# A change to a kernel

A Trainium2 kernel in raw Bass. Each change is traced through the code before it is run; then its result is given, and at the end why.

## The inputs

From the reference program:

~~~python
kernel_name = 'mk_xattn_ffn_d2_seqx_r8_a9daf9'
~~~

The reference program's inputs, by name, type and shape:

~~~text
x: float32 [4, 256, 256]
ctx_512: float32 [4, 256, 64]
L0_xattn_W: float32 [1, 128]
L0_xattn_b: float32 [1]
L0_ffn_gate_weight: float32 [8, 256]
L0_ffn_gate_up_weights: float32 [8, 352, 256]
L0_ffn_down_weights: float32 [8, 256, 176]
L0_ffn_shared_gate_up: float32 [704, 256]
L0_ffn_shared_down: float32 [256, 352]
L1_xattn_Wq: float32 [64, 64]
L1_xattn_Wk: float32 [64, 64]
L1_xattn_gamma_raw: float32 []
L1_ffn_gate_weight: float32 [64, 256]
L1_ffn_w_gate: float32 [64, 256, 96]
L1_ffn_w_up: float32 [64, 256, 96]
L1_ffn_w_down: float32 [64, 96, 256]
~~~

## The kernel

This version passes the check below. Parts that the changes do not touch are left out, as marked.

~~~python
from contextlib import ExitStack
import concourse.bass as bass
from concourse import mybir
F32 = mybir.dt.float32
F32R = mybir.dt.float32r
I32 = mybir.dt.int32
ALU = mybir.AluOpType
ACT = mybir.ActivationFunctionType
AX = mybir.AxisListType
P = 128
B, N, H = 4, 256, 256
D = 64
TILES = B * N // P
TPB = N // P
KH = H // P
# ... lines 16 to 23 left out
GU = KH * 2 * P
BANKS = 4
AHEAD = 3
HIDS = 5
TOPK = 76
ROUNDS8 = -(-TOPK // 8)
HEADS = 4
# ... lines 31 to 37 stand in the diff
RING = 4
UN = 2 * RING
NI = E1 // UN
SENT_LEVEL = 16 * TPB
HX = H + K1 + 1
PAIRS = E1 // 2
# ... lines 44 to 50 left out
class Steps:
    def __init__(self, eng, sem, base=0):
        self.eng, self.sem, self.base, self.n = eng, sem, base, 0
    def add(self, ins):
        ins.then_inc(self.sem, 1)
        self.n += 1
    def wait(self):
        self.eng.wait_ge(self.sem, self.base + self.n)
    def link(self, *ins):
        for i in ins:
            self.add(i)
        self.wait()
def build(nc, ctxT_d, xp_d, small_d, qk_d, gu_d, dn_d, w1_d, wd_d, out):
    es = ExitStack()
    with es:
        def sb(name, shape, dt=F32, scope=es):
            return scope.enter_context(nc.sbuf_tensor(name, shape, dt))
        def sem(name):
            return es.enter_context(nc.semaphore(name))
        xs_dram = nc.dram_tensor("slots_in", [E1 * CAP, HX], F32, kind="Internal").ap()
        fill = xs_dram.rearrange("(a p q) h -> a p (q h)", p=P, q=8)
        FILLS = fill.shape[0]
        z_dram = nc.dram_tensor("levels_out", [K1 * B * N, H], F32, kind="Internal").ap()
        z_level = z_dram.rearrange("(a p q) h -> a p (q h)", a=K1, p=P)
        ident = sb("ident", [P, P])
        ones = sb("ones", [P, P])
        before = sb("before", [P, P])
        iota64 = sb("iota64", [P, E1])
        neg_half = sb("neg_half", [P, TILES])
        x1 = sb("x1", [P, TILES, H])
        small = sb("small", [P, KH * E0 + KH * E1 + 2])
        gate0T = small[:, 0:KH * E0].rearrange("p (k e) -> p k e", k=KH)
        gate1T = small[:, KH * E0:KH * (E0 + E1)].rearrange("p (k e) -> p k e", k=KH)
        gam0 = small[:, KH * (E0 + E1):KH * (E0 + E1) + 1]
        b_in = small[:, KH * (E0 + E1) + 1:KH * (E0 + E1) + 2]
# ... lines 86 to 92 left out
        ring = sb("ring", [P, RING * (4 * KH * F1 + 2 * H)])
# ... lines 94 to 97 left out
        w_gu, w_lo = two_kinds("w_gu", [P, NCH, KH, 2, P])
        w_hi = sb("w_hi", [P, NCH, KH, 2, P], F32R)
        w_dn = sb("w_dn", [P, NCH, H])
# ... lines 101 to 106 left out
        xn, xnT_lo = two_kinds("xn", [P, TILES, H])
        gath2, xnT_hi = two_kinds("gath2", [P, TILES, H])
        xnT_lo, xnT_hi = [v[:, :, :].rearrange("p (b k) n -> p b k n", k=KH) for v in (xnT_lo, xnT_hi)]
# ... lines 110 to 116 left out
        combT = sb("combT", [P, B * N])
        sim = sb("sim", [P, TILES, N])
        sim_t = sb("sim_t", [P, TILES, N])
        simw = sb("simw", [P, TPB, N])
        v8 = sb("v8", [P, B, TPB, 8])
        AS = sb("AS", [P, 2 * TPB, N])
        A, S = AS[:, 0:TPB, :], AS[:, TPB:2 * TPB, :]
        silu = sb("silu", [P, BANKS, N])
        silu_c = sb("silu_c", [P, BANKS, N])
        hid = sb("hid", [P, HIDS, N])
        x2 = sb("x2", [P, TPB, H])
# ... lines 128 to 131 left out
        x3 = sb("x3", [P, TILES, H])
        adj = x3
        xnT = x3[:, :, :].rearrange("p (b k) n -> p b k n", k=KH)
        rows3 = sb("rows3", [P, TILES, HX])
        xn3_all = rows3[:, :, 0:H]
        xn3T = sb("xn3T", [P, KH, N])
# ... lines 138 to 143 left out
        key_i = sb("key_i", [P, TPB, K1], I32)
        exp_i = sb("exp_i", [P, TPB, K1], I32)
        ovf = sb("ovf", [P, TPB, K1])
        slf = sb("slf", [P, TPB, K1])
        slot = sb("slot", [P, TILES, K1], I32)
        junk = comb_x[:, :, :, :].rearrange("p t e q -> p (t e q)").rearrange("p (n e) -> p n e", e=E1)
        zeros = sb("zeros", [P, 8 * HX])[:, :]
        gath5 = zeros[:, 0:TILES * H].rearrange("p (t h) -> p t h", t=TILES)
        flat_ring = ring[:, :]
        W1, WD = RING * 4 * KH * F1, RING * 2 * H
        def w1_pair(a):
# ... lines 155 to 166 stand in the diff
        hid1 = flat_dn[0:F1, 6 * CAP:8 * CAP].rearrange("p (n s) -> p n s", n=2)
        rank_all = sb("rank_all", [P, TILES, K1])
        exp_all = sb("exp_all", [P, TILES, K1])
        top_all = sb("top_all", [P, TILES, K1])
        exp_j = sb("exp_j", [P, 1, K1])
        lg_j = sb("lg_j", [P, 1, E1])
# ... lines 173 to 180 left out
        level_hits = sb("level_hits", [1, RING, K1])
        level_count = sb("level_count", [1, RING])
        sends = sb("sends", [1, 2, RING], I32)
        level_row = sb("level_row", [1, K1], I32)
        stores = sb("stores", [1, 2, K1], I32)
# ... lines 186 to 189 left out
        gath += [flat_ring[:, i * TILES * H:(i + 1) * TILES * H].rearrange("p (t h) -> p t h", t=TILES)
# ... lines 191 to 194 left out
        more = sb("more", [P, 1], I32)
        flat_xn3 = rows3[:, :, :].rearrange("p t h -> p (t h)")
        ctxT, qT = flat_xn3[0:D, 0:B * N], flat_xn3[0:D, B * N:2 * B * N]
        kT = AS[0:D, :, :].rearrange("p t n -> p (t n)")
        flat_hi = w_hi[:, :, :, :, :].rearrange("p c k g f -> p (c k g f)")
        W2, X2 = 2 * 4 * KH * F1, 2 * KH * CAP
        w1_hi, w1_lo = [flat_hi[:, n * W2:(n + 1) * W2].rearrange("p (a f) -> p a f", a=2) for n in range(2)]
        xsT_hi, xsT_lo = [flat_hi[:, 2 * W2 + n * X2:2 * W2 + (n + 1) * X2]
                          .rearrange("p (n k s) -> p n k s", n=2, k=KH) for n in range(2)]
        bank = [es.enter_context(nc.psum_tensor(f"bank{i}", [P, 512], F32)) for i in range(8)]
# ... lines 205 to 210 stand in the diff
        def comb_cols(b):
            if b in (0, 3):
                return bank[5][:, N:2 * N]
            return bank[6][:, (b - 1) * N:b * N]
        consts = sem("consts")
        ld_ctx = sem("ld_ctx")
# ... lines 217 to 233 left out
        var_ready = sem("var_ready")
        rsq_ready = sem("rsq_ready")
# ... lines 236 to 279 left out
        ld_w1 = [sem(f"ld_w1_{i}") for i in range(RING)]
        ld_xs = [sem(f"ld_xs_{i}") for i in range(RING)]
        st_z = [sem(f"st_z_{i}") for i in range(2)]
        z_row_ready = sem("z_row_ready")
        place_steps = sem("place_steps")
        places_ready = sem("places_ready")
        xs_tr = sem("xs_tr")
        xsT_high = sem("xsT_high")
        xsT_ready = sem("xsT_ready")
        w1_high = sem("w1_high")
        w1_ready = sem("w1_ready")
        gu1_done = sem("gu1_done")
        silu1_ready = sem("silu1_ready")
# ... lines 293 to 298 stand in the diff
        chosen_counted = sem("chosen_counted")
        more_ready = sem("more_ready")
        plan_steps = sem("plan_steps")
        acc_steps = sem("acc_steps")
        pick_steps = sem("pick_steps")
# ... lines 304 to 316 left out
        def gu_part(c):
            return [i for i, (c0, c1) in enumerate(GU_PARTS) if c0 <= c < c1][0]
# ... lines 319 to 321 left out
        def _(sp):
            def dma(dst, src, s):
                return sp.dma_start(dst, src).then_inc(s, 16)
            dma(ctxT[:, :], ctxT_d, ld_ctx)
            for b in range(B):
                dma(x1[:, b * TPB:(b + 1) * TPB, :].rearrange("p t h -> p (t h)"), xp_d[b], ld_x[b])
            for i, (c0, c1) in enumerate(GU_PARTS):
                dma(w_gu[:, c0:c1, :, :, :].rearrange("p c k g f -> p c (k g f)"),
                    gu_d[c0:c1].rearrange("c p f -> p c f"), ld_gu[i])
                if i == 0:
                    dma(w_dn[:, :, :].rearrange("p c h -> p (c h)"), dn_d, ld_dn)
            def load_weights(p, a):
                dma(w1_pair(a), w1_d[bass.ds(p, 1)].rearrange("a q f -> (a q) f"), ld_w1[a])
                dma(wd_sb[:, a, :, :].rearrange("p n h -> p (n h)"),
                    wd_d[bass.ds(p, 1)].rearrange("a f h -> (a f) h"), ld_w1[a])
            sp.wait_ge(zeros_ready, 2)
            for a in range(FILLS):
                dma(fill[a], zeros, zero_fill)
            for a in range(RING):
# ... lines 341 to 352 stand in the diff
                        load_rows(a, a)
                if isinstance(r, int):
                    for p in range(E1 // 2 - RING):
                        sp.wait_ge(y1_done, 2 * p + 2)
                        load_rows(p + RING, p % RING)
                        load_weights(p + RING, p % RING)
                    return
                with sp.Fori(0, NI - 1) as i:
                    for a in range(RING):
                        sp.wait_ge(y1_done, r * E1 + UN * i + 2 * a + 2)
                        load_rows(RING * (i + 1) + a, a)
                        load_weights(RING * (i + 1) + a, a)
            def load_level(lv, lands):
                to = gath[lv][:, :, :].rearrange("p t h -> p (t h)")
                if lv < K1 - 1:
                    dma(to, z_level[lv], lands[lv])
                else:
                    part = TILES * H // 4
                    for n in range(4):
                        dma(to[:, n * part:(n + 1) * part], z_level[lv][:, n * part:(n + 1) * part], ld_z_last[n])
# ... lines 373 to 379 stand in the diff
                    if lv == LATE:
                        sp.wait_ge(y1_done, E1)
# ... lines 382 to 388 stand in the diff
                with sp.Fori(0, TILES) as j:
                    sp.wait_ge(acc_done, r * TILES + j + 1)
                    dma(out_tile[bass.ds(j, 1)].rearrange("a p h -> (a p) h"),
                        x3[:, bass.ds(j, 1), :].rearrange("p a h -> p (a h)"), out_done)
            sp.wait_ge(hid_ready, B * NCH)
            sp.wait_ge(sent, 16 * (TILES - TPB) * K1)
            sp.wait_ge(sends_ready, 2)
            for a in range(RING):
                need = [sp.value_load(sends[0:1, n, a:a + 1], min_val=SENT_LEVEL, max_val=SENT_LEVEL * K1 // 2)
                        for n in range(2)]
                for n in range(2):
                    sp.wait_ge(sent_last[n], need[n])
                load_rows(a, a)
            for n in range(2):
                sp.wait_ge(sent_last[n], SENT_LEVEL * K1 // 2)
# ... lines 404 to 406 left out
            sp.wait_ge(out_done, 16 * TILES)
            sp.wait_ge(more_ready, 1)
            again = sp.value_load(more[0:1, 0:1], min_val=0, max_val=1)
            with sp.If(again):
                with sp.Fori(1, MORE) as r:
                    sp.wait_ge(y1_done, r * E1)
                    for a in range(RING):
                        load_weights(a, a)
                    sp.wait_ge(sent_more, r * 16 * TILES * K1)
# ... lines 416 to 418 left out
                sp.wait_ge(out_done, MORE * 16 * TILES)
        @block.gpsimd
        def _(pool):
            pool.memset(idle[:, :], 0.0).then_inc(pool_steps, 1)
            pool.memset(neg_half[:, :], -0.5).then_inc(pool_steps, 1)
            pool.memset(ident[:, :], 0.0).then_inc(pool_steps, 1)
            pool.memset(before[:, :], 1.0).then_inc(pool_steps, 1)
            pool.iota(iota64[:, :], pattern=[[1, E1]], base=0, channel_multiplier=0,
                      allow_small_or_imprecise_dtypes=True).then_inc(consts, 1)
            pool.memset(ones[:, :], 1.0).then_inc(consts, 1)
            pool.wait_ge(pool_steps, 4)
            pool.affine_select(out=ident[:, :], in_=ident[:, :], compare_op=ALU.not_equal, fill=1.0, base=0,
                               pattern=[[-1, P]], channel_multiplier=1).then_inc(consts, 1)
            pool.affine_select(out=before[:, :], in_=before[:, :], compare_op=ALU.is_gt, fill=0.0, base=0,
                               pattern=[[1, P]], channel_multiplier=-1).then_inc(consts, 1)
            for h in range(2):
                pool.memset(zeros[:, h * 4 * HX:(h + 1) * 4 * HX], 0.0).then_inc(zeros_ready, 1)
# ... lines 436 to 438 left out
            def scaled(g):
                b, c = divmod(g, NCH)
                pool.wait_ge(silu_ready, g + 1)
                pool.tensor_tensor(silu_c[:, g % BANKS, :], silu[:, g % BANKS, :], combT[:, b * N:(b + 1) * N],
                                   ALU.mult).then_inc(scaled_ready, 1)
            def scatter(j, k, signal):
                pool.indirect_dma_start(xs_dram, bass.IndirectOffsetOnAxis(ap=slot[:, j, k:k + 1], axis=0),
                                        rows3[:, j, :], None, bounds_check=E1 * CAP - 1,
                                        oob_is_err=False).then_inc(signal, 16)
# ... lines 448 to 465 left out
                weights_low0(c)
            done = 0
            for b in range(B):
                if b == 1:
                    pool.wait_ge(zero_fill, 16 * FILLS)
# ... lines 471 to 476 stand in the diff
                            pool.wait_ge(combT_ready, 1)
                        if b == 1 and c == NSH:
                            pool.wait_ge(combT_ready, 3)
                        scaled(b * NCH + c)
                    if b == 0 and NSH <= c < NSH + NCH - 8:
# ... lines 482 to 484 left out
                    if b > 0 and c == 13:
                        pool.wait_ge(slot_ready, b)
                        pool.wait_ge(places_ready, 1)
# ... lines 488 to 505 left out
            for lv in range(K1):
                if lv >= 2:
                    pool.wait_ge(sent_last[lv % 2], lv // 2 * SENT_LEVEL)
                for t in range(TPB):
                    scatter(q * TPB + t, K1 - 1 - lv, sent_last[lv % 2])
# ... lines 511 to 513 left out
            def until(s, n, again):
                if again:
                    pool.sem_clear(idled)
                pool.wait_ge(s, n)
                if again:
                    idle_step()
# ... lines 520 to 531 stand in the diff
            pool.wait_ge(more_ready, 1)
            again = pool.value_load(more[0:1, 0:1], min_val=0, max_val=1)
            with pool.If(again):
                with pool.Fori(1, MORE) as r:
                    with pool.Fori(0, TILES) as j:
                        pool.sem_clear(idled)
                        pool.wait_ge(staged, 2 * ((r - 1) * TILES + j + 1))
                        idle_step()
                        for k in range(K1):
                            pool.indirect_dma_start(xs_dram, bass.IndirectOffsetOnAxis(ap=slot[:, 0, k:k + 1], axis=0),
                                                    stage[:, 0, :], None, bounds_check=E1 * CAP - 1,
                                                    oob_is_err=False).then_inc(sent_more, 16)
                    with pool.Fori(0, NI) as i:
                        for a in range(RING):
                            scatter_pair(r, i, a)
        @block.tensor
        def _(pe):
            pe.wait_ge(ld_qk, 16)
            pe.wait_ge(ld_ctx, 16)
            for j in range(TILES):
                i = pe.matmul(bank[4][:, j:j + 1], ctxT[:, j * P:(j + 1) * P], w_i, start=True, stop=True)
            i.then_inc(si_done, 1)
            for h in range(2):
                pe.matmul(bank[h][:, :], wj_b, ctxT[:, h * 512:(h + 1) * 512], start=True, stop=True)\
                    .then_inc(z_ready, 1)
            def queries_keys(h):
                if h == 1:
                    pe.wait_ge(qkT_ready, 2)
                for n in (1, 0):
                    pe.matmul(bank[6 if n else 3][0:D, :], wqkT[:, n, :], ctxT[:, h * 512:(h + 1) * 512],
                              start=True, stop=True).then_inc(qk_done, 1)
            def similarity(b):
# ... lines 564 to 568 left out
                for t in range(TPB):
                    j = b * TPB + t
                    i = pe.matmul(sim_bank[b][:, t * N:(t + 1) * N], qT[:, j * P:(j + 1) * P],
                                  kT[:, b * N:(b + 1) * N], start=True, stop=True)
                i.then_inc(sim_done, 1)
            def turn_xn(b):
# ... lines 575 to 579 left out
                for k in range(KH):
                    for t in range(TPB):
                        i = pe.transpose(xnT_bank[b][:, k * N + t * P:k * N + (t + 1) * P],
                                         xn[:, b * TPB + t, k * P:(k + 1) * P], ident[:, :])
                i.then_inc(xn_tr, 1)
            def logits0(b):
                pe.wait_ge(xnT_ready, b + 1)
                for t in range(TPB):
                    j = b * TPB + t
                    for k in range(KH):
                        i = pe.matmul(lg0_bank[:, j * E0:(j + 1) * E0], xnT[:, b, k, t * P:(t + 1) * P], gate0T[:, k, :],
                                      start=(k == 0), stop=(k == KH - 1))
                i.then_inc(lg0_done, 1)
            def turn_comb(b):
                for t in range(TPB):
                    i = pe.transpose(comb_cols(b)[:, t * P:(t + 1) * P],
                                     comb_x[:, b * TPB + t, :, :].rearrange("p e q -> p (e q)"), ident[:, :])
                i.then_inc(comb_tr, 1)
            def gate_up(g):
# ... lines 599 to 606 left out
                for gu in range(2):
                    for k in range(KH):
                        o = gu_bank[g % BANKS][0:m, gu * N:(gu + 1) * N]
# ... lines 610 to 612 left out
                        i = pe.matmul(o, low, xnT_hi[:, b, k, :], start=False, stop=(k == KH - 1))
                i.then_inc(gu_done, 1)
            def down(g):
# ... lines 616 to 622 left out
                for t in range(TPB):
                    i = pe.matmul(y_bank[b % 2][:, t * H:(t + 1) * H], hid[0:m, g % HIDS, t * P:(t + 1) * P],
# ... lines 625 to 627 left out
            def turn_xn3(q):
                pe.wait_ge(xn3_ready, TPB * (q + 1))
                for k in range(KH):
                    for t in range(TPB):
                        i = pe.transpose(bank[6][:, k * N + t * P:k * N + (t + 1) * P],
                                         xn3_all[:, q * TPB + t, k * P:(k + 1) * P], ident[:, :])
                i.then_inc(xn3_tr, 1)
            def logits1(q):
                pe.wait_ge(xn3T_ready, q + 1)
                for t in range(TPB):
                    for k in range(KH):
                        i = pe.matmul(bank[5][:, t * E1:(t + 1) * E1], xn3T[:, k, t * P:(t + 1) * P],
                                      gate1T[:, k, :], start=(k == 0), stop=(k == KH - 1))
                i.then_inc(lg1_done, 1)
            def ranks(q):
                pe.wait_ge(chosen_ready, q + 1)
                for t in range(TPB):
                    o = bank[5][:, (2 + t) * E1:(3 + t) * E1]
# ... lines 646 to 650 left out
            def turn_A(b):
# ... lines 652 to 654 left out
                for r in range(TPB):
                    for c in range(TPB):
                        i = pe.transpose(bank[6][:, c * N + r * P:c * N + (r + 1) * P],
                                         A[:, r, c * P:(c + 1) * P], ident[:, :])
# ... lines 659 to 713 left out
            pe.transpose(level_bank[0:2 * K1, P:2 * P], levels[:, :], ident[:, :]).then_inc(levels_tr, 1)
            pe.wait_ge(level_max_ready, 1)
            pe.matmul(level_bank[0:1, 2 * P:2 * P + 2 * K1], level_max[:, :], ident[0:2 * K1, 0:2 * K1],
                      start=True, stop=True).then_inc(level_row_done, 1)
            pe.wait_ge(chosen_counted, 1)
            pe.matmul(bank[4][:, 0:E1], ones[:, :], chosen_sum[:, :], start=True, stop=True)\
                .then_inc(count_done, 1)
# ... lines 721 to 734 stand in the diff
                if n == 0:
                    pe.wait_ge(w1_ready, r * (E1 // 2) + i * RING + a + 1)
                if warm:
                    pe.wait_ge(hid1_ready, r * E1 + i * UN + u - 1)
                pe.wait_ge(xsT_ready, r * E1 + i * UN + u + 1)
                for g in range(2):
                    o = bank[n][0:F1, g * CAP:(g + 1) * CAP]
                    for k in range(KH):
                        c = ((n * 2 + g) * KH + k) * F1
                        high, low = [w[:, a % 2, c:c + F1] for w in (w1_hi, w1_lo)]
                        pe.matmul(o, high, xsT_hi[:, n, k, :], start=(k == 0), stop=False)
                        pe.matmul(o, high, xsT_lo[:, n, k, :], start=False, stop=False)
                        ins = pe.matmul(o, low, xsT_hi[:, n, k, :], start=False, stop=(k == KH - 1))
                ins.then_inc(gu1_done, 1)
            def down1(r, i, u, warm):
                a, n = u // 2 % RING, u % 2
# ... lines 751 to 760 stand in the diff
                if not later:
                    for v in range(E1):
                        i, u = divmod(v, UN)
                        if v < E1 - 1:
                            turn_rows(r, i, u + 1)
                        gate_up1(r, i, u, v >= 2)
                        if v >= 1:
                            down1(r, i, u - 1, v >= 3)
                    down1(r, NI - 1, UN - 1, True)
                    return
                for u in range(UN):
# ... lines 772 to 775 left out
                with pe.Fori(1, NI - 1) as i:
                    for u in range(UN):
# ... lines 778 to 780 left out
                for u in range(UN):
                    if u < UN - 1:
                        turn_rows(r, NI - 1, u + 1)
                    gate_up1(r, NI - 1, u, True)
                    down1(r, NI - 1, u - 1, True)
                down1(r, NI - 1, UN - 1, True)
            experts(0)
            pe.wait_ge(more_ready, 1)
            again = pe.value_load(more[0:1, 0:1], min_val=0, max_val=1)
            with pe.If(again):
# ... lines 791 to 793 left out
        def _(act):
            def dma(dst, src, s):
                return act.dma_start(dst, src).then_inc(s, 16)
            dma(qk[:, :], qk_d, ld_qk)
            dma(small[:, :], small_d, ld_small)
            def sigmoid_rows(j):
                act.wait_ge(z_ready, j // 4 + 1)
                act.activation(adj[:, j, :], bank[j // 4][:, j // TPB % 2 * N:(j // TPB % 2 + 1) * N], ACT.Tanh,
                               bias=si[:, j:j + 1], scale=0.5).then_inc(adj_ready, 1)
            def take_qk(i):
                h, n = i // 2, 1 - i % 2
                act.wait_ge(qk_done, i + 1)
                act.copy((kT if n else qT)[:, h * 512:(h + 1) * 512], bank[6 if n else 3][0:D, :])\
# ... lines 807 to 812 left out
            def keep_xnT(b):
                act.wait_ge(xn_tr, b + 1)
                src = xnT_bank[b][:, :].rearrange("p (k n) -> p k n", k=KH)
                act.copy(xnT[:, b, :, :], src).then_inc(xnT_ready, 1)
                act.copy(xnT_hi[:, b, :, :], src).then_inc(xnT_high, 1)
            def weights_high0(c):
                if c in (0, 3, 7):
                    act.wait_ge(ld_gu[gu_part(c)], 16)
                act.copy(w_hi[:, c, :, :, :].rearrange("p k g f -> p (k g f)"),
# ... lines 822 to 851 left out
            def keep_comb(b0, b1):
                n0, n1 = comb_cols(b0), comb_cols(b1)
                act.wait_ge(comb_tr, b1 + 1)
                if b0 == b1:
                    act.copy(combT[:, b0 * N:(b0 + 1) * N], n0).then_inc(combT_ready, 1)
                else:
                    act.copy(combT[:, b0 * N:(b1 + 1) * N], bank[6][:, :]).then_inc(combT_ready, 1)
# ... lines 859 to 869 left out
            def keep_xn3T(q):
                act.wait_ge(xn3_tr, q + 1)
                act.copy(xn3T[:, :, :].rearrange("p k n -> p (k n)"), bank[6][:, :]).then_inc(xn3T_ready, 1)
            def keep_logits(q):
                act.wait_ge(lg1_done, q + 1)
                act.copy(lg_all[:, q * TPB:(q + 1) * TPB, :].rearrange("p t e -> p (t e)"), bank[5][:, 0:TPB * E1])\
                   .then_inc(lg1_ready, 1)
            for g in range(B * NCH):
# ... lines 878 to 880 left out
                act.activation(silu[0:m, g % BANKS, :], gu_bank[g % BANKS][0:m, 0:N], ACT.Silu).then_inc(silu_ready, 1)
# ... lines 882 to 925 left out
            act.activation(lg_all[:, :, :], lg_all[:, :, :], ACT.Exp).then_inc(wexp_ready, 1)
            def gate(r, i, u):
                n = u % 2
                act.wait_ge(gu1_done, r * E1 + i * UN + u + 1)
                act.activation(silu1[:, n, :], bank[n][0:F1, 0:CAP], ACT.Silu).then_inc(silu1_ready, 1)
# ... lines 931 to 940 stand in the diff
                act.copy(xsT_hi[:, n, :, :].rearrange("p k s -> p (k s)"), bank[6 + n][:, 0:KH * CAP])\
                   .then_inc(xsT_high, 1)
            def weights_high(r, i, a):
                act.wait_ge(ld_w1[a % RING], (r * NI + i + a // RING + 1) * 32)
                act.copy(w1_hi[:, a % 2, :], w1_pair(a % RING)).then_inc(w1_high, 1)
            def step(r, i, u, last=False):
                gate(r, i, u)
                if u % 2 == 0 and (u < UN - 2 or not last):
                    weights_high(r, i, u // 2 + 1)
                if not (u == 0 and isinstance(i, int) and i == 0):
                    take(r, i, u - 1)
                if u < UN - 2 or not last:
                    rows_high(r, i, u + 2)
            def experts(r):
# ... lines 955 to 957 left out
                if isinstance(r, int):
                    for v in range(E1):
                        step(r, v // UN, v % UN, v // UN == NI - 1)
                    take(r, NI - 1, UN - 1)
                    return
                for u in range(UN):
                    step(r, 0, u)
                with act.Fori(1, NI - 1) as i:
                    for u in range(UN):
                        step(r, i, u)
                for u in range(UN):
                    step(r, NI - 1, u, True)
                take(r, NI - 1, UN - 1)
            experts(0)
            act.wait_ge(more_ready, 1)
            again = act.value_load(more[0:1, 0:1], min_val=0, max_val=1)
            with act.If(again):
# ... lines 975 to 977 left out
        def _(dve):
# ... lines 979 to 1017 left out
            def route_in(n, j0, j1):
# ... lines 1019 to 1022 left out
                dve.tensor_tensor(pr0[:, j0:j1, :], lg0[:, j0:j1, :],
                                  top0[:, j0:j1, 0:1].to_broadcast([P, j1 - j0, E0]), ALU.subtract).then_inc(pr0_in, 1)
# ... lines 1025 to 1027 left out
            def route_out(n, j0, j1):
                dve.wait_ge(pr0_ready, n)
                s.link(dve.tensor_reduce(sum0[:, j0:j1], pr0[:, j0:j1, :], AX.X, ALU.add),
                       dve.tensor_tensor(eq0[:, j0:j1, :], eq0[:, j0:j1, :], pr0[:, j0:j1, :], ALU.mult))
                s.link(dve.reciprocal(sum0[:, j0:j1], sum0[:, j0:j1]))
                s.link(dve.tensor_tensor(eq0[:, j0:j1, :], eq0[:, j0:j1, :],
                                         sum0[:, j0:j1].unsqueeze(2).to_broadcast([P, j1 - j0, E0]), ALU.mult))
                dve.tensor_copy(comb_x[:, j0:j1, :, :].rearrange("p t e q -> p (t e) q"),
                                eq0[:, j0:j1, :].rearrange("p t e -> p (t e)").unsqueeze(2)
                                .to_broadcast([P, (j1 - j0) * E0, Q0])).then_inc(combx_ready, 1)
            def hidden(g):
# ... lines 1039 to 1046 left out
                dve.tensor_tensor(hid[0:m, g % HIDS, :], src[0:m, g % BANKS, :], gu_bank[g % BANKS][0:m, N:2 * N],
# ... lines 1048 to 1056 left out
            def mirror(b):
                dve.wait_ge(AT_done, b + 1)
                s.link(dve.tensor_tensor(S[:, :, :].rearrange("p t n -> p (t n)"),
                                         A[:, :, :].rearrange("p t n -> p (t n)"), bank[6][:, :], ALU.add))
# ... lines 1061 to 1089 left out
            def find_slots(q):
                now = slice(q * TPB, (q + 1) * TPB)
# ... lines 1092 to 1105 left out
                dve.tensor_tensor(slot[:, now, :], slf[:, :, :], ovf[:, :, :], ALU.add).then_inc(slot_ready, 1)
# ... lines 1107 to 1110 left out
            def plan_slots(s):
                s.link(dve.tensor_scalar(valid[:, :, :], rank_all[:, :, :], float(CAP), None, ALU.is_lt),
                       dve.tensor_scalar(clamp[:, :, :], rank_all[:, :, :], 0.0, float(CAP - 1), ALU.max, ALU.min))
# ... lines 1114 to 1116 left out
            s.link(dve.tensor_scalar(chosen_sum[:, :], iota64[:, :], float((1 << RANK_BITS) // P), 1.0 / P,
# ... lines 1118 to 1121 left out
            dve.tensor_scalar(si[:, :], bank[4][:, 0:TILES], 0.5, b_half[:, :], ALU.mult, ALU.add)\
# ... lines 1123 to 1218 left out
            s.link(dve.tensor_reduce(levels[:, 0:K1], exp_all[:, :, :].rearrange("p t k -> p k t"), AX.X, ALU.max),
# ... lines 1220 to 1224 left out
            dve.tensor_reduce(level_max[:, :], level_bank[0:2 * K1, P:2 * P], AX.X, ALU.max).then_inc(level_max_ready, 1)
# ... lines 1226 to 1228 left out
            s.link(*[dve.scalar_tensor_tensor(out=level_hits[:, a, :], in0=level_bank[0:1, 2 * P + K1:2 * P + 2 * K1],
                                              scalar=-float(2 * a + 1), in1=ones[0:1, 0:K1], op0=ALU.is_ge,
                                              op1=ALU.mult, accum_out=level_count[:, a:a + 1])
                     for a in range(RING)])
            s.link(*[dve.tensor_scalar(sends[:, n, :], level_count[:, :], float(1 - n), None, ALU.add)
# ... lines 1234 to 1236 left out
            for n in range(2):
                dve.tensor_scalar(sends[:, n, :], sends[:, n, :], float(SENT_LEVEL), float(SENT_LEVEL),
                                  ALU.mult, ALU.max).then_inc(sends_ready, 1)
            dve.wait_ge(count_done, 1)
            s.link(dve.scalar_tensor_tensor(out=cnt64[:, :], in0=iota64[:, :], scalar=-float(1 << RANK_BITS),
                                            in1=bank[4][:, 0:E1], op0=ALU.mult, op1=ALU.add))
            s.link(dve.tensor_reduce(cnt[:, :], cnt64[:, :], AX.X, ALU.max))
            dve.tensor_scalar(more[:, :], cnt[:, :], float(CAP + 1), None, ALU.is_gt).then_inc(more_ready, 1)
            s.link(dve.tensor_copy(max_all[:, :], top_all[:, :, 0]))
            dve.tensor_tensor(lg_all[:, :, :], lg_all[:, :, :], max_all[:, :].unsqueeze(2).to_broadcast([P, TILES, E1]),
                              ALU.subtract).then_inc(wexp_in, 1)
            plan_slots(s)
            s.link(dve.tensor_copy(level_row[:, :], level_bank[0:1, 2 * P:2 * P + K1]))
# ... lines 1250 to 1258 stand in the diff
                dve.wait_ge(xsT_high, r * E1 + i * UN + u + 1)
                high, low = [v[:, n, :, :].rearrange("p k s -> p (k s)") for v in (xsT_hi, xsT_lo)]
                dve.tensor_tensor(low, bank[6 + n][:, 0:KH * CAP], high.bitcast(F32), ALU.subtract)\
                   .then_inc(xsT_ready, 1)
            def weights_low(r, i, a):
                dve.wait_ge(w1_high, r * (E1 // 2) + i * RING + a + 1)
                dve.tensor_tensor(w1_lo[:, a % 2, :], w1_pair(a % RING), w1_hi[:, a % 2, :].bitcast(F32),
                                  ALU.subtract).then_inc(w1_ready, 1)
            def place_rows(r, i, a):
# ... lines 1268 to 1285 stand in the diff
                dve.wait_ge(silu1_ready, r * E1 + i * UN + u + 1)
                dve.tensor_tensor(hid1[:, n, :], silu1[:, n, :], bank[n][0:F1, CAP:2 * CAP], ALU.mult)\
                   .then_inc(hid1_ready, 1)
            def pick(s, j, u):
                if u == 0:
                    s.link(dve.tensor_scalar(exp_j[:, :, :], exp_all[:, bass.ds(j, 1), :], 1.0, None, ALU.mult),
                           dve.tensor_scalar(lg_j[:, :, :], lg_all[:, bass.ds(j, 1), :], 1.0, None, ALU.mult))
                elif u < UN - 1:
                    ks = range(0, 2) if u == 1 else range(u, u + 1)
                    for k in ks:
                        s.add(dve.scalar_tensor_tensor(out=junk[:, k, :], in0=iota64[:, :],
# ... lines 1297 to 1300 left out
                else:
                    s.link(dve.scalar_tensor_tensor(out=junk[:, u, :], in0=iota64[:, :],
                                                    scalar=exp_j[:, 0, u:u + 1], in1=lg_j[:, 0, :],
                                                    op0=ALU.is_equal, op1=ALU.mult, accum_out=top_j[:, 0, u:u + 1]))
                    s.link(dve.tensor_scalar(top_all[:, bass.ds(j, 1), :], top_j[:, :, :], 1.0, None, ALU.mult))
            def experts(r):
                first = isinstance(r, int)
                weights_low(r, 0, 0)
                rows_low(r, 0, 0)
# ... lines 1310 to 1315 stand in the diff
                        hidden1(r, i, u)
                        if v < E1 - 2:
                            if u % 2 == 0:
                                weights_low(r, i, u // 2 + 1)
                            rows_low(r, i, u + 2)
# ... lines 1321 to 1324 left out
                with dve.Fori(0, NI - 1) as i:
                    for u in range(UN):
# ... lines 1327 to 1331 left out
                for u in range(UN):
                    hidden1(r, NI - 1, u)
                    if u % 2 == 0:
                        place_rows(r, NI - 1, u // 2)
                    if u < UN - 2:
                        if u % 2 == 0:
                            weights_low(r, NI - 1, u // 2 + 1)
                        rows_low(r, NI - 1, u + 2)
            def combine(r):
                dve.sem_clear(acc_steps)
                steps = Steps(dve, acc_steps)
                for lv in range(K1):
                    last = lv == K1 - 1
                    if not last:
                        dve.wait_ge(ld_z[lv], (r + 1) * 16)
                    for j in range(TILES):
                        if last:
                            dve.wait_ge(ld_z_last[j // 2], (r + 1) * 16)
                        ins = dve.scalar_tensor_tensor(out=x3[:, j, :], in0=gath[lv][:, j, :],
                                                       scalar=w_now[:, j, K1 - 1 - lv:K1 - lv], in1=x3[:, j, :],
                                                       op0=ALU.mult, op1=ALU.add)
                        if last:
                            ins.then_inc(acc_done, 1)
                        else:
                            steps.add(ins)
# ... lines 1357 to 1360 left out
            ws.link(dve.tensor_reduce(wsum[:, :], top_all[:, :, :], AX.X, ALU.add))
            ws.link(dve.reciprocal(wsum[:, :], wsum[:, :]))
            ws.link(dve.tensor_tensor(top_all[:, :, :], top_all[:, :, :],
                                      wsum[:, :].unsqueeze(2).to_broadcast([P, TILES, K1]), ALU.mult))
# ... lines 1365 to 1367 left out
            again = dve.value_load(more[0:1, 0:1], min_val=0, max_val=1)
            with dve.If(again):
                with dve.Fori(1, MORE) as r:
# ... lines 1371 to 1374 left out
                    s2.link(dve.tensor_scalar(rank_all[:, :, :], rank_all[:, :, :], -float(CAP), None, ALU.add))
                    plan_slots(s2)
                    s2.link(dve.tensor_tensor(w_now[:, :, :], valid[:, :, :], top_all[:, :, :], ALU.mult))
                    s2.link(dve.tensor_scalar(ovf_all[:, :, :], valid[:, :, :], -BIG, BIG, ALU.mult, ALU.add),
                            dve.scalar_tensor_tensor(out=slf_all[:, :, :], in0=exp_all[:, :, :], scalar=float(CAP),
                                                     in1=clamp[:, :, :], op0=ALU.mult, op1=ALU.add))
                    s2.link(dve.tensor_tensor(slf_all[:, :, :], slf_all[:, :, :], ovf_all[:, :, :], ALU.add))
                    with dve.Fori(0, TILES) as j:
                        for n in range(2):
                            dve.wait_ge(sent_last[n], SENT_LEVEL * K1 // 2)
                        dve.tensor_scalar(slot[:, 0:1, :], slf_all[:, bass.ds(j, 1), :], 1.0, None, ALU.mult)\
                           .then_inc(staged, 1)
                        dve.tensor_scalar(stage[:, :, :], rows3[:, bass.ds(j, 1), :], 1.0, None, ALU.mult)\
# ... lines 1388 to 1393 left out
def kernel(**inputs):
# ... lines 1395 to 1400 left out
    def turned(gate):
        return gate.T.reshape(KH, P, -1).transpose(1, 0, 2).reshape(P, -1)
    def column(a):
        return _np.broadcast_to(a.reshape(1, 1), (P, 1))
    small = _np.concatenate([turned(v['L0_ffn_gate_weight']), turned(v['L1_ffn_gate_weight']),
                             column(v['L1_xattn_gamma_raw']), column(v['L0_xattn_b'])], axis=1)
    W = v['L0_xattn_W']
    qk = _np.concatenate([v['L1_xattn_Wq'].T, v['L1_xattn_Wk'].T, W[:, :D].T,
                          _np.broadcast_to(W[:, D:].T, (D, P))], axis=1)
    shared = _np.zeros((2, NSH * P, H), f32)
    shared[:, :FS] = v['L0_ffn_shared_gate_up'].reshape(2, FS, H)
    routed = v['L0_ffn_gate_up_weights'].reshape(E0, 2, Q0, RJ, H).transpose(1, 3, 0, 2, 4).reshape(2, RJ * P, H)
    rows = _np.concatenate([shared, routed], axis=1).reshape(2, NCH, P, KH, P)
    gate_up0 = rows.transpose(1, 4, 3, 0, 2).reshape(NCH, P, GU)
    shared_dn = _np.zeros((NSH * P, H), f32)
    shared_dn[:FS] = v['L0_ffn_shared_down'].T
    routed_dn = v['L0_ffn_down_weights'].reshape(E0, H, Q0, RJ).transpose(3, 0, 2, 1).reshape(RJ * P, H)
    down0 = _np.concatenate([shared_dn, routed_dn]).reshape(NCH, P, H).transpose(1, 0, 2).reshape(P, NCH * H)
    w1 = _np.stack([v['L1_ffn_w_gate'], v['L1_ffn_w_up']]).reshape(2, E1 // 2, 2, P, KH, F1)
    gate_up1 = w1.transpose(1, 3, 2, 0, 4, 5).reshape(E1 // 2, P, 4 * KH * F1)
    down1 = v['L1_ffn_w_down'].reshape(E1 // 2, 2, F1, H).transpose(0, 2, 1, 3).reshape(E1 // 2, F1, 2 * H)
    laid = [v['ctx_512'].reshape(B * N, D).T,
            v['x'].reshape(B, TPB, P, H).transpose(0, 2, 1, 3).reshape(B, P, TPB * H),
# ... lines 1424 to 1430 left out
    args.append(nc.dram_tensor("out_0_dram", (B, N, H), F32, kind="ExternalOutput").ap())
# ... lines 1432 to 1434 left out
~~~

## The check

Each version is built for the chip and then run in the instruction-level simulator with its race detector on. The run must end, and the outputs must be finite and agree with the reference within bounds. A version can fail by a data race, a semaphore race, a deadlock, NaN or inf, wrong values, a read of memory that it has not written, or a refusal by the build. The simulator fills memory that was never written with NaN and refuses most reads of bytes that still belong to an earlier tile. The race detector takes semaphore waits and drains, with what follows from them, as order. Queue order serves between TensorE's matmuls and transposes, except in the row-tile case below; on another engine it does not order a compute instruction's write after an earlier compute instruction's read, whatever the distance. It also counts as data races, when nothing orders them, two engines on one PSUM bank and 32-partition quadrant, reads included; two matmuls from different row tiles of one tiling mode into one bank and quadrant; and two Pool instructions in which different Q7 cores both read or both write the same 16 partitions, the cores being counted from each operand's start partition. A wait on an engine's compute instruction covers its earlier compute instructions. Most reads of SBUF or PSUM bytes last written under another tensor's name are refused, padding included.

## Change 1, to the kernel above

~~~diff
--- before.py
+++ after.py
@@ -31,7 +31,9 @@
 SIM_SCALE = 1.0 / ((D // HEADS) ** 0.5 * HEADS)
 E1, K1, F1 = 64, 8, 96
 CAP = 192
-SH = CAP // 2
+REST = CAP - P
+XS_LOADS = 16 * 3
+Z_PAIR = 16 * 3
 MORE = -(-(B * N) // CAP)
 BIG = float(1 << 20)
 RANK_BITS = 10
@@ -155,12 +157,13 @@
             return flat_ring[:, a * W1 // RING:(a + 1) * W1 // RING]
         wd_sb = flat_ring[0:F1, W1:W1 + WD].rearrange("p (a n h) -> p a n h", a=RING, n=2)
         flat_gu = w_gu[:, :, :, :, :].rearrange("p c k g f -> p (c k g f)")
-        XS = RING * 4 * HX
-        xs_sb = flat_gu[0:SH, 0:XS].rearrange("p (a n s h) -> p a n s h", a=RING, n=2, s=2)
-        ys_sb = flat_gu[0:SH, XS:XS + 8 * H].rearrange("p (a n s h) -> p a n s h", a=2, n=2, s=2)
-        below = sb("below", [SH, 2, 2, K1])
-        level = sb("level", [SH, 2, 2])
-        z_row = sb("z_row", [SH, RING, 2, 2], I32)
+        XS = RING * 3 * HX
+        xs_sb = flat_gu[:, 0:XS].rearrange("p (a s h) -> p a s h", a=RING, s=3)
+        ys_sb = flat_gu[:, XS:XS + 6 * H].rearrange("p (a s h) -> p a s h", a=2, s=3)
+        pair_exp = sb("pair_exp", [P, PAIRS, 3])
+        below = sb("below", [P, 3, K1])
+        level = sb("level", [P, 3])
+        z_row = sb("z_row", [P, RING, 3], I32)
         stage = sb("stage", [P, 1, HX])
         flat_dn = w_dn[:, :, :].rearrange("p c h -> p (c h)")
         silu1 = flat_dn[0:F1, 4 * CAP:6 * CAP].rearrange("p (n s) -> p n s", n=2)
@@ -205,6 +208,7 @@
         level_bank = bank[0]
         gu_bank = [bank[0], bank[1], bank[7], bank[4]]
         y_bank = [bank[2], bank[3]]
+        rest_bank = [bank[4], bank[5]]
         sim_bank = [bank[4], bank[6], bank[3], bank[6]]
         xnT_bank = [bank[2], bank[3], bank[6], bank[3]]
         lg0_bank = bank[5]
@@ -293,6 +297,7 @@
         hid1_ready = sem("hid1_ready")
         y1_done = sem("y1_done")
         ys_ready = sem("ys_ready")
+        rest_ready = sem("rest_ready")
         wexp_in = sem("wexp_in")
         wexp_ready = sem("wexp_ready")
         count_done = sem("count_done")
@@ -341,12 +346,14 @@
                 load_weights(a, a)
             for a in range(K1):
                 dma(z_level[a], zeros[:, 0:TILES * H], zero_fill_out)
-            xs_pair = xs_dram.rearrange("(p n q s) h -> p q n (s h)", n=2, q=SH, s=2)
+            xs_pair = xs_dram.rearrange("(p n q) h -> p q n h", n=2, q=CAP)
             out_tile = out.rearrange("b (t p) h -> (b t) p h", p=P)
             def one(v, p):
                 return v[bass.ds(p, 1)].rearrange("a q n f -> (a q) n f")
             def load_rows(p, a):
-                dma(xs_sb[:, a, :, :, :].rearrange("p n s h -> p n (s h)"), one(xs_pair, p), ld_xs[a])
+                dma(xs_sb[:, a, 0:2, :], one(xs_pair[:, 0:P, :, :], p), ld_xs[a])
+                for n in range(2):
+                    dma(xs_sb[n * REST:(n + 1) * REST, a, 2:3, :], one(xs_pair[:, P:CAP, n:n + 1, :], p), ld_xs[a])
             def experts(r):
                 if not isinstance(r, int):
                     for a in range(RING):
@@ -373,7 +380,7 @@
             def load_levels():
                 sp.wait_ge(stores_ready, 2)
                 for lv in range(K1):
-                    need = [sp.value_load(stores[0:1, n, K1 - 1 - lv:K1 - lv], min_val=64, max_val=64 * (PAIRS // 2))
+                    need = [sp.value_load(stores[0:1, n, K1 - 1 - lv:K1 - lv], min_val=Z_PAIR, max_val=Z_PAIR * (PAIRS // 2))
                             for n in range(2)]
                     for n in range(2):
                         sp.wait_ge(st_z[n], need[n])
@@ -382,7 +389,7 @@
                     load_level(lv, ld_z)
             def load_levels_again(r):
                 for n in range(2):
-                    sp.wait_ge(st_z[n], (r + 1) * 64 * (PAIRS // 2))
+                    sp.wait_ge(st_z[n], (r + 1) * Z_PAIR * (PAIRS // 2))
                 for lv in range(K1):
                     load_level(lv, ld_z)
             def results(r):
@@ -471,6 +478,13 @@
                     pool.wait_ge(simt_ready, B)
                     pool.iota(rows3[:, :, HX - 1:HX].rearrange("p t a -> p (t a)"), pattern=[[1, TILES]], base=0,
                               channel_multiplier=TILES, allow_small_or_imprecise_dtypes=True).then_inc(places_ready, 1)
+                    pool.iota(pair_exp[:, :, 0:2], pattern=[[2, PAIRS], [1, 2]], base=0, channel_multiplier=0,
+                              allow_small_or_imprecise_dtypes=True).then_inc(places_ready, 1)
+                    pool.wait_ge(places_ready, 2)
+                    for n in range(2):
+                        pool.iota(pair_exp[n * REST:(n + 1) * REST, :, 2], pattern=[[2, PAIRS]], base=n,
+                                  channel_multiplier=0, allow_small_or_imprecise_dtypes=True).then_inc(places_ready, 1)
+                    pool.wait_ge(places_ready, 4)
                 for c in range(NCH):
                     if c >= NSH:
                         if b == 0 and c == NSH:
@@ -520,12 +534,14 @@
             def scatter_pair(r, i, a):
                 again = not isinstance(r, int)
                 until(z_row_ready, r * PAIRS + i * RING + a + 1, again)
-                for n in range(2):
-                    until(ys_ready, r * E1 + i * UN + 2 * a + n + 1, again)
-                    for h in range(2):
-                        pool.indirect_dma_start(z_dram, bass.IndirectOffsetOnAxis(ap=z_row[:, a, n, h:h + 1], axis=0),
-                                                ys_sb[:, a % 2, n, h, :], None, bounds_check=K1 * B * N - 1,
-                                                oob_is_err=False).then_inc(st_z[a % 2], 16)
+                for n in range(3):
+                    if n < 2:
+                        until(ys_ready, r * E1 + i * UN + 2 * a + n + 1, again)
+                    else:
+                        until(rest_ready, r * PAIRS + i * RING + a + 1, again)
+                    pool.indirect_dma_start(z_dram, bass.IndirectOffsetOnAxis(ap=z_row[:, a, n:n + 1], axis=0),
+                                            ys_sb[:, a % 2, n, :], None, bounds_check=K1 * B * N - 1,
+                                            oob_is_err=False).then_inc(st_z[a % 2], 16)
             pool.wait_ge(zero_fill_out, 16 * K1)
             for p in range(PAIRS):
                 scatter_pair(0, p // RING, p % RING)
@@ -721,14 +737,14 @@
             def turn_rows(r, i, u):
                 a, n = u // 2 % RING, u % 2
                 if n == 0:
-                    pe.wait_ge(ld_xs[a], (r * NI + i + u // UN + 1) * 16)
+                    pe.wait_ge(ld_xs[a], (r * NI + i + u // UN + 1) * XS_LOADS)
                 if not (isinstance(r, int) and isinstance(i, int) and r == 0 and i == 0 and u < 2):
                     pe.wait_ge(xsT_ready, r * E1 + i * UN + u - 1)
                 for k in range(KH):
-                    for h in range(2):
-                        ins = pe.transpose(bank[6 + n][:, k * CAP + h * SH:k * CAP + (h + 1) * SH],
-                                           xs_sb[:, a, n, h, 0:H].rearrange("p (q k) -> p k q", k=KH)[:, k, :],
-                                           ident[0:SH, 0:SH])
+                    for h, at in enumerate((slice(0, P), slice(n * REST, (n + 1) * REST))):
+                        ins = pe.transpose(bank[6 + n][:, k * CAP + h * P:(k * CAP + P) if h == 0 else (k + 1) * CAP],
+                                           xs_sb[at, a, 2 if h else n, 0:H].rearrange("p (q k) -> p k q", k=KH)[:, k, :],
+                                           ident[at, at])
                 ins.then_inc(xs_tr, 1)
             def gate_up1(r, i, u, warm):
                 a, n = u // 2, u % 2
@@ -751,10 +767,12 @@
                 pe.wait_ge(hid1_ready, r * E1 + i * UN + u + 1)
                 if warm:
                     pe.wait_ge(ys_ready, r * E1 + i * UN + u - 1)
-                for h in range(2):
-                    ins = pe.matmul(bank[2 + n][0:SH, h * H:(h + 1) * H], hid1[:, n, h * SH:(h + 1) * SH],
-                                    wd_sb[:, a, n, :], start=True, stop=True)
-                ins.then_inc(y1_done, 1)
+                pe.matmul(bank[2 + n][:, 0:H], hid1[:, n, 0:P], wd_sb[:, a, n, :], start=True, stop=True)
+                if warm and n == 0:
+                    if not (isinstance(r, int) and isinstance(i, int) and i * RING + u // 2 < 2):
+                        pe.wait_ge(rest_ready, r * PAIRS + i * RING + u // 2 - 1)
+                pe.matmul(rest_bank[u // 2 % 2][n * REST:(n + 1) * REST, 0:H], hid1[:, n, P:CAP], wd_sb[:, a, n, :],
+                          start=True, stop=True).then_inc(y1_done, 1)
             def experts(r):
                 later = not isinstance(r, int)
                 turn_rows(r, 0, 0)
@@ -931,10 +949,11 @@
             def take(r, i, u):
                 a, n = u // 2 % 2, u % 2
                 if n == 0 and not (isinstance(i, int) and isinstance(r, int) and i == 0 and u < 4):
-                    act.wait_ge(st_z[a], (r * (PAIRS // 2) + i * (RING // 2) + u // 4) * 64)
+                    act.wait_ge(st_z[a], (r * (PAIRS // 2) + i * (RING // 2) + u // 4) * Z_PAIR)
                 act.wait_ge(y1_done, r * E1 + i * UN + u + 1)
-                act.copy(ys_sb[:, a, n, :, :].rearrange("p s h -> p (s h)"), bank[2 + n][0:SH, :])\
-                   .then_inc(ys_ready, 1)
+                act.copy(ys_sb[:, a, n, :], bank[2 + n][:, 0:H]).then_inc(ys_ready, 1)
+                if n == 1:
+                    act.copy(ys_sb[:, a, 2, :], rest_bank[a][:, 0:H]).then_inc(rest_ready, 1)
             def rows_high(r, i, u):
                 n = u % 2
                 act.wait_ge(xs_tr, r * E1 + i * UN + u + 1)
@@ -1250,9 +1269,9 @@
             s.link(dve.tensor_scalar(stores[:, 1, :], level_row[:, :], 2, None, ALU.add))
             s.link(dve.tensor_scalar(stores[:, 0, :], level_row[:, :], 2, None, ALU.logical_shift_right),
                    dve.tensor_scalar(stores[:, 1, :], stores[:, 1, :], 2, None, ALU.logical_shift_right))
-            dve.tensor_scalar(stores[:, 0, :], stores[:, 0, :], 64.0, 64.0, ALU.mult, ALU.add)\
+            dve.tensor_scalar(stores[:, 0, :], stores[:, 0, :], float(Z_PAIR), float(Z_PAIR), ALU.mult, ALU.add)\
                .then_inc(stores_ready, 1)
-            dve.tensor_scalar(stores[:, 1, :], stores[:, 1, :], 64.0, 64.0, ALU.mult, ALU.max)\
+            dve.tensor_scalar(stores[:, 1, :], stores[:, 1, :], float(Z_PAIR), float(Z_PAIR), ALU.mult, ALU.max)\
                .then_inc(stores_ready, 1)
             def rows_low(r, i, u):
                 n = u % 2
@@ -1268,18 +1287,18 @@
                 first = isinstance(r, int) and isinstance(i, int)
                 if not first:
                     dve.sem_clear(place_steps)
-                dve.wait_ge(ld_xs[a], (r * NI + i + 1) * 16)
+                dve.wait_ge(ld_xs[a], (r * NI + i + 1) * XS_LOADS)
                 if not (first and i == 0):
-                    dve.wait_ge(st_z[a % 2], (r * (PAIRS // 2) + i * (RING // 2) + a // 2 - 1) * 64)
+                    dve.wait_ge(st_z[a % 2], (r * (PAIRS // 2) + i * (RING // 2) + a // 2 - 1) * Z_PAIR)
                 s = Steps(dve, place_steps)
                 if first:
                     s.base = 2 * (i * RING + a)
-                now = iota64[0:SH, bass.ds(i * UN + 2 * a, 2)]
-                s.link(dve.tensor_tensor(below[:, :, :, :], xs_sb[:, a, :, :, H:H + K1],
-                                         now.unsqueeze(2).unsqueeze(3).to_broadcast([SH, 2, 2, K1]), ALU.is_le))
-                s.link(dve.tensor_reduce(level[:, :, :], below[:, :, :, :], AX.X, ALU.add))
-                dve.scalar_tensor_tensor(out=z_row[:, a, :, :], in0=level[:, :, :], scalar=float(B * N),
-                                         in1=xs_sb[:, a, :, :, HX - 1], op0=ALU.mult, op1=ALU.add)\
+                now = pair_exp[:, bass.ds(i * RING + a, 1), :].rearrange("p a s -> p (a s)")
+                s.link(dve.tensor_tensor(below[:, :, :], xs_sb[:, a, :, H:H + K1],
+                                         now.unsqueeze(2).to_broadcast([P, 3, K1]), ALU.is_le))
+                s.link(dve.tensor_reduce(level[:, :], below[:, :, :], AX.X, ALU.add))
+                dve.scalar_tensor_tensor(out=z_row[:, a, :], in0=level[:, :], scalar=float(B * N),
+                                         in1=xs_sb[:, a, :, HX - 1], op0=ALU.mult, op1=ALU.add)\
                    .then_inc(z_row_ready, 1)
             def hidden1(r, i, u):
                 n = u % 2
@@ -1310,6 +1329,7 @@
                 rows_low(r, 0, 1)
                 if first:
                     dve.wait_ge(wexp_ready, 1)
+                    dve.wait_ge(places_ready, 4)
                     ps = Steps(dve, pick_steps)
                     for v in range(E1):
                         i, u = divmod(v, UN)
~~~

### Trace

1. The diff, hunk by hunk.
 - Constants: REST = 192-128 = 64, XS_LOADS = 48, Z_PAIR = 48; SH goes.
 - Views: xs_sb [128, 4, 3, HX] and ys_sb [128, 2, 3, H] in w_gu; new pair_exp; below, level and z_row reshaped.
 - rest_bank = banks 4 and 5; new semaphore rest_ready.
 - SP: three loads per pair on ld_xs; store thresholds use Z_PAIR.
 - Pool: three new iotas on places_ready; three scatters per pair.
 - PE: turn_rows splits 128 + 64; down1 splits into bank 2+n and rest_bank.
 - ACT: take copies the rest at n == 1. DVE: stores, place_rows, wait on places_ready 4.

2. Extents. HX = 256+8+1 = 265. XS = 4*3*265 = 3180 and ys_sb ends at 3180+1536 = 4716, where the old end was 4240+2048 = 6288. The views shrink along the row and widen to 128 partitions, which w_gu has. Named SBUF changes: pair_exp adds 32*3*4 = 384 bytes and the others fall by a few dozen. The growth is small and the total cannot be formed.

3. Load shapes. `one(xs_pair[:, 0:P, :, :], p)` is [128, 2, 265] against xs_sb[:, a, 0:2, :]. The rest is [64, 1, 265] into partitions 0:64 for n=0 and 64:128 for n=1. Each expert's 192 slots are covered once. All 128 x 3 rows of a slot are written, under w_gu. Could partitions 96:128 still be read as layer 0 weights? SP passes `sp.wait_ge(hid_ready, B * NCH)` first, which follows all gate_up work.

4. ld_xs counts. Three DMAs give 48; PE and DVE wait for 48 on the first trip, 96 on the second. Can the next trip's increments fill the first wait? The reload of slot a waits y1_done >= 2p+2. That follows hidden1 of u=2p+1, and place_rows(p) stands earlier on DVE after hidden1 of u=2p. Both waits and both readers are past, so neither the data nor the count is exposed.

5. Transposes. For n=1, h=1 the input is xs_sb[64:128, a, 2, ...] and the identity is ident[64:128, 64:128], a true 64x64 identity with the same start partition. Output columns for k=0: 0:128 and 128:192; for k=1: 192:320 and 320:384. This matches `bank[6 + n][:, 0:KH * CAP]`. Do different row tiles meet in one bank? Bank 6 sees the full array and the 64-row tile at 0; bank 7 sees the full array and the 64-row tile at 64. Two different row tiles of one mode do not share a bank here. Reuse of a bank by u waits xsT_ready >= u-1, the evacuation of u-2. The Trainium skill has matmuls start and complete in program order, so xs_tr on the last transpose covers the group.

6. Down. hid1[:, n, 0:128] gives 128 output rows in bank 2+n; hid1[:, n, 128:192] gives 64 rows at partition 0 or 64 of rest_bank, a legal column start. Both operands start at partition 0. Does start=True for n=1 harm n=0's rest? The Trainium skill on PSUM says only has_written bits of the written quadrants are cleared, not data; quadrants 2-3 only.

7. rest_bank reuse. Pairs 0 and 1 take banks 4 and 5 with no wait. Pair 2, n=0 (down of u=4, warm) waits rest_ready >= 1, pair 0's copy. Pair 31 waits >= 30, which is pair 29's. n=1 follows behind n=0. ACT reads after y1_done 2p+2, when both halves are written, while PE's next pair uses the other bank.

8. Old users of banks 4 and 5. DVE reads `bank[4][:, 0:E1]` for cnt64 before its experts, and PE's first rest write needs hid1_ready 1 from later on DVE. ACT's keep_logits from bank 5 precedes its gate work, and silu1_ready precedes hid1_ready. DVE's rank reads precede likewise. Closed for round 0. In later rounds the warm flag of the first downs is in omitted lines; if warm, the threshold r*32-1 is right, and otherwise DVE has already combined the previous round's stored results before producing hid1.

9. ys_sb. ACT take at pair p, n=0 waits st_z[p%2] >= 48*(p//2): pair 2 waits 48, pair 31 waits 720 = 15*48. The slot-2 copy at n=1 lies behind that wait. Pool waits ys_ready 2p+1, 2p+2, then rest_ready p+1, so each scatter has its rows.

10. Shared st_z. place_rows(p) waits 48*(p//2-1), the completion of pair p-4. Can pair p-2 fill it early? Pair p-2's ys rows are written only after ACT waited for all of pair p-4, so no. Stores: expert 63 gives (63>>2)*48+48 = 768 and ((63+2)>>2)*48 = 768, both equal to the maximum 48*16. Expert 0 gives 48 and max(0, 48) = 48.

11. pair_exp. The first iota writes 2*pair+{0,1} into columns 0:2; the other two write 2*pair+n on partitions n*64 of column 2. Is this a Pool core clash? The full iota uses core 4 for partitions 64-79, the one starting at 64 uses core 0. `pool.wait_ge(places_ready, 2)` separates them. The two half iotas touch disjoint partitions, and `pool.wait_ge(places_ready, 4)` follows before further Pool work. The older wait for 1 is then already met. DVE waits 4 before its first place_rows, so no unwritten read.

12. place_rows arithmetic. now is [128, 3], broadcast to [128, 3, 8], matching xs_sb[:, a, :, H:H+8]. An empty slot has zeros: level 8, row 8192, above the bound 8191, dropped. Full rows give level*1024 + token. Is level rewritten under the previous STT's read? The next pair's tensor_tensor is linked first; that wait covers the earlier STT. The base 2*(i*RING+a) still matches two links.

13. Deadlock. Pair 2's down needs rest_ready 1, made in ACT step(2) from y1_done 2. ACT's take of pair 2 needs scatter 0, which needs z_row_ready 1 and rest_ready 1, both earlier. No cycle appears; the same offsets hold through pair 31.

14. Weighing. Every count, shape and reuse closes on printed lines. The riskiest new access is the rest matmul into banks 4/5, closed by `pe.wait_ge(rest_ready, ... - 1)` and, for its first use, by hid1_ready coming after DVE's bank reads. Next is the partition-64 iota, closed by the wait for 2. Remaining doubt lies in omitted overlays, the semaphore count and the builder's handling of the 64-row transposes. The forecast is a pass.

Verdict before the run: it passes the check (chance of passing: 82 in 100).

### Result

The version passed the check. It also gave the right result on a Trainium2 chip.

## Why change 1 passed

A near version failed with a data race:

~~~text
RaceCondition: Serialization hazard (Pool instruction with Q7 core 0 writing SBUF partitions 64-79 then Pool instruction with Q7 core 4 writing SBUF partitions 64-79): the earlier instruction is Pool instruction #48 and engine Pool is only synchronized with Pool instructions through #46 when the current instruction issues; two Q7 cores both reading, or both writing, the same 16 SBUF partitions at the same time can corrupt data and hang the Pool engine (seen on trn2 hardware). Make the Pool engine wait for the earlier instruction's completion before it issues the current one.
Earlier instruction:
[cut]
~~~

From that version to this one:

~~~diff
--- before.py
+++ after.py
@@ -485,4 +485,5 @@
                         pool.iota(pair_exp[n * REST:(n + 1) * REST, :, 2], pattern=[[2, PAIRS]], base=n,
                                   channel_multiplier=0, allow_small_or_imprecise_dtypes=True).then_inc(places_ready, 1)
+                    pool.wait_ge(places_ready, 4)
                 for c in range(NCH):
                     if c >= NSH:
~~~

The easiest place to break is the fill of `pair_exp` on Pool. The iota with `base=n` for n = 1 starts at partition 64, so by the rule that Q7 cores are counted from the operand's start partition, core 0 writes partitions 64-79. The next Pool instruction that covers all 128 partitions has core 4 write those same 16 partitions. Pool's queue does not keep the cores in step: the Trainium skill on the GPSIMD engine says core k starts the next instruction once its own share is done.

Two waits close both sides. `pool.wait_ge(places_ready, 2)` separates the earlier full-width iotas from the half-width ones. `pool.wait_ge(places_ready, 4)` separates the half-width ones from the Pool work that follows in the `for c in range(NCH)` loop.

The near version lacks only the second wait. Its message has core 0 writing 64-79 first and core 4 second, with Pool synchronized only through #46 when the earlier instruction is #48. That order fits the n = 1 iota followed by a later full-width Pool write. The message does not print the later instruction; likely it is a `scaled` multiply or other Pool work in the left-out lines. DVE's own `dve.wait_ge(places_ready, 4)` orders DVE only and gives Pool nothing.

The trace in hindsight. The forecast was right. Step 11 decided it: it named core 4 against core 0 on partitions 64-79 and quoted both the wait for 2 and the wait for 4. Its reason for the second wait, "before further Pool work", is the one the near version confirms. Step 14 ranked the `rest_bank` matmul as riskiest and cited only the wait for 2 for the iota, though the near version broke on the wait for 4. Steps 8 and 14 rested partly on left-out lines: the warm flag of later rounds, the overlays and the semaphore count. The pass settles the build doubts, including the 64-row transposes; whether the `again` rounds ran is not shown.

To carry over. When a Pool compute instruction is added whose operand starts at a partition other than 0, check for a completion wait or an explicit drain on Pool both before it and after it, against every other Pool instruction in which another core also writes the 16 partitions that it writes, or also reads the 16 partitions that it reads.
